# A change to a kernel

A Trainium2 kernel in raw Bass. Each change is traced through the code before it is run; then its result is given, and at the end why.

## The inputs

The reference program's inputs, by name, type and shape:

~~~text
x: float32 [8, 512, 256]
ctx_1024: float32 [8, 512, 256]
mask_Bx16xSxS2_ff0: float32 [8, 16, 512, 512]
L0_attn_Wq_amp: float32 [256, 256]
L0_attn_Wk_amp: float32 [256, 256]
L0_attn_Wq_phi: float32 [256, 256]
L0_attn_Wk_phi: float32 [256, 256]
L0_attn_Wv: float32 [256, 256]
L0_attn_Wo: float32 [256, 256]
L0_attn_score_log_scale: float32 [16]
L0_xattn_W_q: float32 [256, 512]
L0_xattn_W_k: float32 [256, 512]
L0_xattn_W_v: float32 [256, 256]
L0_xattn_W_o: float32 [256, 256]
L0_xattn_lambda_q1: float32 [16, 16]
L0_xattn_lambda_k1: float32 [16, 16]
L0_xattn_lambda_q2: float32 [16, 16]
L0_xattn_lambda_k2: float32 [16, 16]
L0_xattn_rms_scale: float32 [16]
L0_ffn_w_router: float32 [256]
L0_ffn_w_block: float32 [256, 256]
~~~

## The kernel

This version passes the check below. Parts that the changes do not touch are left out, as marked.

~~~python
import itertools
from dataclasses import dataclass, field
import numpy as np
from contextlib import ExitStack
import concourse.bass as bass
from concourse import mybir
P = 128
B, S, D, H = 8, 512, 256, 16
DH = D // H
TB = S // P
DC = D // P
F = 2 * DH
TERMS = P // F
VW = DH + 1
HALF = H // 2
BANK = 512
K_SEL = int(S * 0.75)
SELF_EPS, LN_EPS, RMS_EPS = 1e-6, 1e-5, 1e-5
# ... lines 19 to 23 left out
QUADS1, QUADS2 = H // 4, H // 2
# ... lines 25 to 28 left out
SLOTS = G2
FIRST_TURN, TURNS = -2, B + 1
# ... lines 31 to 36 left out
def each(first, step):
    return {first + step * a: a for a in range(TB)}
@dataclass
class Plan:
# ... lines 41 to 86 left out
    def __post_init__(self):
        starts = list(enumerate(self.SELF_START))
# ... lines 89 to 91 left out
        self.SELF_BACK = {start + 8: q for q, start in starts}
        self.CROSS_EVAC = {8 * q + 10: q for q in range(QUADS2 - 1)}
# ... lines 94 to 100 stand in the diff
        uses += [("A", ("qT1", 1, at.T1_LATE[n]), [("q1_stacked", TB + at.T1_LATE[n])]),
                 ("A", ("kT1", 1, at.T1_LATE[n]), [("k1_stacked", TB + at.T1_LATE[n])])]
    if n in at.T1_EARLY:
        uses += [("P", ("qT1", 0, at.T1_EARLY[n]), [("q1_stacked", at.T1_EARLY[n])]),
                 ("P", ("kT1", 0, at.T1_EARLY[n]), [("k1_stacked", at.T1_EARLY[n])])]
# ... lines 106 to 161 left out
PER = dict(
    xT_in=1, x_in=1, ctx_in=1, mask_in0=H, mask_in1=H, out_st=1,
    misc_full=0, scores1=G1, exps1=G1, scores2=G2, exps2=G2, causal=QUADS1 * CAUSAL, pv1=QUADS1 * 3, pv2=G2 // 2,
    oT1_sb=QUADS1, oT2_sb=QUADS2, mask_seen=2 * H,
# ... lines 166 to 204 left out
class Batch:
    def __init__(self, n, reg=None):
        self.n, self.reg, self.exact = n, reg, reg is not None
        self.per = PER_EXACT if self.exact else PER
        self.buf = 0 if self.exact else n % 2
    def back(self, main, exact=1):
        return Batch(self.n - (exact if self.exact else main), self.reg)
    def at(self, n, const=0):
        return self.n * n + const if self.reg is None else self.reg * n + (self.n * n + const)
# ... lines 214 to 216 left out
        self.T, self.X, self.A, self.P = batch(t - 1), batch(t), batch(t + 1), batch(t + 2)
        self.at = PLANS[t] if t in PLANS else STEADY
    def stage(self, name):
        return dict(T=self.T, X=self.X, A=self.A, P=self.P)[name]
MAIN = [Turn(t) for t in range(FIRST_TURN, TURNS)]
# ... lines 222 to 226 left out
        for turn in MAIN:
# ... lines 228 to 252 left out
        self.exact, last = {}, {}
# ... lines 254 to 258 left out
def build(nc, t):
    f32, f16, i32 = mybir.dt.float32, mybir.dt.float16, mybir.dt.int32
    ALU, ACT, AX = mybir.AluOpType, mybir.ActivationFunctionType, mybir.AxisListType
    with ExitStack() as ctx:
        def sb(name, shape, dt=f32):
            return ctx.enter_context(nc.sbuf_tensor(name, [P, *shape], dt))
        def ps(name, words):
            return ctx.enter_context(nc.psum_tensor(name, [P, words], f32))
        sem = {e: ctx.enter_context(nc.semaphore(e)) for e in (*PER, *ROUND, "s_k", "s_q", "c_k", "c_q", "above", "flag_sum", "flag_pe", "flag")}
        stag_out = [ctx.enter_context(nc.semaphore(f"stag_out{r}")) for r in range(4)]
        st_in = [ctx.enter_context(nc.semaphore(f"st_in{r}")) for r in range(4)]
# ... lines 270 to 275 stand in the diff
        w_v1, w_o1 = sb("w_v1", [DC, D]), sb("w_o1", [DC, D])
        w_q2, w_k2 = sb("w_q2", [DC, 2 * D]), sb("w_k2", [DC, 2 * D])
        w_v2, w_o2, w_ffn = sb("w_v2", [DC, D]), sb("w_o2", [DC, D]), sb("w_ffn", [DC, D])
        w_route = sb("w_route", [D])
        ident, ident16 = sb("ident", [P]), sb("ident16", [P], f16)
# ... lines 281 to 286 left out
        xT, x_tok, ctxT = sb("xT", [DC, S]), sb("x_tok", [2, TB, D]), sb("ctxT", [DC, S])
        mask_t = sb("mask_t", [2, 2 * S])
        work = sb("work", [3, TB, 2 * D])
        sp, tt, sn = (work[:, i] for i in range(3))
# ... lines 291 to 296 left out
        vals1, vals2 = sb("vals1", [TB, H, VW]), sb("vals2", [TB, H, VW])
        ex = sb("ex", [RING2 + RING1, 2 * BANK])
        lam_in = ex[:, 0, :].rearrange("p (n d) -> p n d", d=D)
        w_new = [ex[:, 2 + i, :].rearrange("p (c n) -> p c n", c=DC) for i in range(2)]
        lam_prod = ex[:, 1, 0:2 * D].rearrange("p (n d) -> p n d", d=D)
        oT = sb("oT", [2, S])
        den1, rden1 = sb("den1", [QUADS1, TB, 4]), sb("rden1", [TB, 4])
        att1, att2, att_T = sb("att1", [TB, D]), sb("att2", [TB, D]), sb("att_T", [DC, S])
        xT2 = sb("xT2", [DC, S])
        y = sb("y", [TB, D])
        st6, mv, rstd = sb("st6", [3, TB, 6]), sb("mv", [3, TB, 2]), sb("rstd", [3, TB])
# ... lines 308 to 321 left out
        psO = [ps("psO0", BANK), ps("psO1", BANK)]
        psM = [ps("psM0", BANK), ps("psM1", BANK)]
        def nth(b, event, k=0):
            n, scale = b.per[event], 16 if event in DMA_EVENTS else 1
            assert -1 <= k < max(n, 1) and (n or k < 0), (event, k)
            return sem[event], b.at(n * scale, ((B * PER[event] if b.exact else 0) + k + 1) * scale)
        def wait(eng, b, event, k=0):
            if b.exact or b.n >= 0:
                eng.wait_ge(*nth(b, event, k))
# ... lines 331 to 333 left out
        def bank(b, use):
            return psM[(BANKS.exact[use][0] if b.exact else BANKS.use[b.n, use]) % 2]
        def bank16(b, use):
            return bank(b, use)[:, :].bitcast(f16)
        def filled(b, use):
            if b.exact:
                return sem["misc_full"], b.at(len(BANKS.exact), BANKS.total + BANKS.exact[use][0] + 1)
# ... lines 341 to 346 stand in the diff
            n, scale = ROUND[event], 16 if event == "c_mask" else 1
            return sem[event], i * (n * scale) + (k + 1) * scale
# ... lines 349 to 375 left out
        def if_needed(eng, body, first=lambda: None):
# ... lines 377 to 386 left out
        def _(sp_):
            def chunks(name):
                return t[name].rearrange("(c p) n -> p c n", p=P)
            def load(dst, src, landed):
                sp_.dma_start(dst, src).then_inc(landed, 16)
            def load_xT(b):
                wait(sp_, b.back(1), "phi_sb", TB - 1)
                wait(sp_, b.back(1), "v1_sb", 1)
                sp_.dma_start(xT[:], t["xT"][b.at(1)].rearrange("(c p) s -> p c s", p=P)).then_inc(sem["xT_in"], 16)
            def load_x(b):
                wait(sp_, b.back(2), "y2", 1)
                sp_.dma_start(x_tok[:, b.buf], t["x"][b.at(1)].rearrange("(a p) d -> p a d", p=P)
                              ).then_inc(sem["x_in"], 16)
            def load_ctx(b):
# ... lines 401 to 406 stand in the diff
                    wait(sp_, b, "mask_seen", n - 2)
                else:
                    wait(sp_, b.back(1), "mask_seen", 2 * H - 2 + n)
                sp_.dma_start(mask_t[:, n % 2, :], rows[:, (n % 2) * 2 * S:(n % 2 + 1) * 2 * S]
                              ).then_inc(sem[f"mask_in{n % 2}"], 16)
            def send2(b, name, half, j):
                use = (name, half, j)
                r, k = BANKS.sent[b.n, use]
                wait(sp_, b, name + "_split", 2 * half + j)
                if k > 1:
                    sp_.wait_ge(st_in[r], 16 * TERMS * (k - 1))
# ... lines 418 to 420 left out
            def stack2(b, name, half, j):
# ... lines 422 to 424 left out
                sp_.wait_ge(stag_out[r], 16 * k)
                wait(sp_, b.back(1), "scores2", G2 // 2 * (half + 1) - 1)
                for part in range(2):
                    for term in terms[part]:
                        row = j * (P // 2) + term * DH
                        sp_.dma_start(st[row:row + DH, half * HALF:(half + 1) * HALF, :],
                                      scratch[r, part].rearrange("(h d) s -> d h s", h=HALF)).then_inc(st_in[r], 16)
# ... lines 432 to 440 left out
            for i, name in enumerate(("xW_q", "xW_k")):
                sp_.dma_start(w_new[i], chunks(name)).then_inc(w_in, 16)
# ... lines 443 to 448 left out
            for turn in MAIN:
                T, X, A, P_, at = turn.T, turn.X, turn.A, turn.P, turn.at
                for n in range(SLOTS):
# ... lines 452 to 463 left out
                    if A is not None and n in at.K2_EARLY:
                        send2(A, "k2", 0, at.K2_EARLY[n])
                    if A is not None and n in at.Q2_EARLY:
                        send2(A, "q2", 0, at.Q2_EARLY[n])
                    if n in at.SCANS:
                        m = at.SCANS.index(n) + 2
                        if m < 2 * H and X is not None:
# ... lines 471 to 476 stand in the diff
                        load_ctx(A)
                    if P_ is not None and P_.n + 1 < B and n == at.LOAD_XT:
                        load_xT(Batch(P_.n + 1))
            def again(b):
                def mask_round(i, c, qb, r):
                    sp_.wait_ge(*nth_in_round(i, "c_z", -1))
# ... lines 483 to 490 left out
        def _(pool):
            nc.gpsimd.memset(tt[:, :, :], 1.0).then_inc(pool_const, 1)
            nc.gpsimd.memset(minus_half[:], -0.5).then_inc(pool_const, 1)
            for vals in (vals1, vals2):
                nc.gpsimd.memset(vals[:, :, :, DH:VW], 1.0).then_inc(pool_const, 1)
            pool.wait_ge(pool_const, 4)
            nc.gpsimd.affine_select(out=ident[:], in_=tt[:, 0, 0:P], compare_op=ALU.is_equal, fill=0.0, base=0,
                                    pattern=[[-1, P]], channel_multiplier=1).then_inc(pool_const, 1)
            nc.gpsimd.affine_select(out=tie[:], in_=tt[:, 0, 0:P], compare_op=ALU.is_gt, fill=0.0, base=0,
                                    pattern=[[-1, P]], channel_multiplier=1).then_inc(pool_const, 1)
# ... lines 501 to 515 stand in the diff
                nc.gpsimd.tensor_tensor(sp[:, a, :], sp[:, a, :], tt[:, a, :], ALU.add).then_inc(sem["softplus"], 1)
                wait(pool, b, "softplus", a)
                nc.gpsimd.tensor_tensor(tt[:, a, :], sp[:, a, :], sp[:, a, :], ALU.mult).then_inc(sem["sq1"], 1)
            def scale_amplitudes(b):
                wait(pool, b, "rs_scaled")
                for a in range(TB):
                    v = sp[:, a, :].rearrange("p (g d) -> p g d", d=DH)
                    nc.gpsimd.tensor_tensor(v, v, rs[:, a, :].unsqueeze(2).broadcast_to((P, 2 * H, DH)), ALU.mult
                                            ).then_inc(sem["amp_n"], 1)
            def rotate(b, a):
# ... lines 526 to 531 stand in the diff
                tile = ex1(g)
                wait(pool, b, "exps1", g)
# ... lines 534 to 541 left out
            def squares(b):
                if not b.exact:
                    wait(pool, b, "o2_diff", 0)
                wait(pool, b.back(1), "out_st")
                nc.gpsimd.tensor_tensor(y[:], att2[:], att2[:], ALU.mult).then_inc(sem["o2_sq"], 1)
            def layer_norm_rstd(b, n):
                wait(pool, b, f"aggr{n}", TB - 1)
                hold(pool, b)
                nc.gpsimd.tensor_scalar(rstd[:, n - 1, :], mv[:, n - 1, :, 1], LN_EPS, None, ALU.add
                                        ).then_inc(sem[f"ln{n}_var"], 1)
                wait(pool, b, f"ln{n}_var")
                nc.gpsimd.tensor_tensor(rstd[:, n - 1, :], rstd[:, n - 1, :], minus_half[:], ALU.pow
                                        ).then_inc(sem[f"ln{n}_rstd"], 1)
            def normalise(b, n, event):
                for a in range(TB):
                    wait(pool, b, f"ln{n}_rstd")
                    hold(pool, b)
                    nc.gpsimd.tensor_scalar(y[:, a, :], y[:, a, :], mv[:, n - 1, a, 0:1], rstd[:, n - 1, a:a + 1],
# ... lines 560 to 581 stand in the diff
                    if P_ is not None and n == at.ROTATE_AT:
# ... lines 583 to 590 stand in the diff
                scale_amplitudes(b)
                for a in range(TB):
                    rotate(b, a)
                layer_norm_rstd(b, 1)
                pool.wait_ge(sem["c_out"], b.reg * (H * TB) + H * TB)
                squares(b)
                layer_norm_rstd(b, 2)
                normalise(b, 2, "x2")
                layer_norm_rstd(b, 3)
                normalise(b, 3, "out")
                store(b)
                wait(pool, b, "out_st")
# ... lines 603 to 608 stand in the diff
                pool.wait_ge(sem["above"], 1)
                for a in range(TB):
# ... lines 611 to 614 left out
        def _(act):
# ... lines 616 to 621 left out
            nc.scalar.activation(head_scale[:], head_scale[:], ACT.Exp).then_inc(act_const, 1)
            act.wait_ge(pool_const, POOL_CONST)
# ... lines 624 to 629 stand in the diff
                wait(act, b, ln_event)
                nc.scalar.activation(out, out, ACT.Exp, scale=-0.5).then_inc(sem[event], 1)
            def self_exps(b, g):
# ... lines 633 to 635 left out
                else:
                    wait(act, b.back(1), "pv1", value_set(G1 + g - RING1))
                nc.scalar.activation(ex1(g), pair(b, 1, g)[:, :], ACT.Exp, scale=1.0).then_inc(sem["exps1"], 1)
            def cross_exps(b, g):
# ... lines 640 to 642 left out
                else:
                    wait(act, b.back(1), "pv2", (G2 + g - RING2) // 2)
# ... lines 645 to 654 left out
            def log_part(b, a):
                act.wait_ge(*filled(b, ("amp", a)))
                if b.exact:
                    wait(act, b.back(1), "k1_stacked", TB - 1)
                else:
                    wait(act, b.back(1), "lo1", 2 * TB + 2 * a + 1)
# ... lines 661 to 665 left out
            def phases(b):
                table("sin_tanh")
                halves = [slice(0, 2), slice(2, TB)]
                for i, h in enumerate(halves):
                    wait(act, b, "phi_sb", 2 * i + 1)
                    nc.scalar.activation(sn[:, h, :], sn[:, h, :], ACT.Tanh).then_inc(sem["tanh"], 1)
                for i, h in enumerate(halves):
                    wait(act, b, "tanh", i)
                    wait(act, b, "ss1", 2 * i + 1)
                    nc.scalar.activation(tt[:, h, :], sn[:, h, :], ACT.Sin, scale=PI_IN).then_inc(sem["sin"], 1)
                for i, h in enumerate(halves):
                    wait(act, b, "sin", i)
                    nc.scalar.activation(sn[:, h, :], sn[:, h, :], ACT.Sin, scale=PI_IN / 2).then_inc(sem["half_sin"], 1)
                table("exp_ln")
            def amplitude_rs(b):
# ... lines 681 to 686 stand in the diff
                    act.wait_ge(*filled(b, ("ffn", p)))
                    nc.scalar.activation(g_t[:, p, :], bank(b, ("ffn", p))[:, :], ACT.Gelu_apprx_tanh
                                         ).then_inc(sem["h_g"], 1)
                table("exp_ln")
            def to_sbuf(b, name, event, dst):
                for c in range(DC):
                    act.wait_ge(*filled(b, (name, c)))
                    nc.scalar.activation(dst[:, c, :], bank(b, (name, c))[:, :], ACT.Copy).then_inc(sem[event], 1)
            def cross_values(b, half):
                act.wait_ge(*filled(b, ("v2", half)))
                nc.scalar.activation(vals2[:, :, half * HALF:(half + 1) * HALF, 0:DH], bank(b, ("v2", half)).rearrange(
                    "p (a h d) -> p a h d", a=TB, d=DH), ACT.Copy).then_inc(sem["v2_sb"], 1)
            def stack_k1(b, half, a):
                act.wait_ge(*filled(b, ("kT1", half, a)))
                nc.scalar.activation(k1_st[:, :, a * P:(a + 1) * P], bank16(b, ("kT1", half, a)).rearrange(
                    "p (h c) -> p h c", h=HALF), ACT.Copy).then_inc(sem["k1_stacked"], 1)
            def body(turn):
                T, X, A, P_, at = turn.T, turn.X, turn.A, turn.P, turn.at
                for n in range(SLOTS):
# ... lines 706 to 711 left out
                    if A is not None and n in at.T1_LATE:
                        stack_k1(A, 1, at.T1_LATE[n])
                    if P_ is not None and n in at.T1_EARLY:
                        stack_k1(P_, 0, at.T1_EARLY[n])
                    if T is not None and n == at.RMS_AT:
# ... lines 717 to 722 stand in the diff
                        cross_values(X, 1)
                    if A is not None and n == at.V2_EARLY:
                        cross_values(A, 0)
                    if P_ is not None and n in at.AMP:
                        log_part(P_, at.AMP[n])
                    if P_ is not None and n == at.RS_AT:
                        amplitude_rs(P_)
# ... lines 730 to 736 stand in the diff
                phases(b)
                amplitude_rs(b)
# ... lines 739 to 750 left out
        def _(dve):
# ... lines 752 to 759 left out
            v.tensor_scalar(head_scale[:], head_scale[:], DH ** -0.5, None, ALU.mult).then_inc(dve_const, 1)
            dve.wait_ge(pool_const, POOL_CONST)
            dve.wait_ge(dve_const, DVE_FIRST + 1)
            def lambda_sums():
                dve.wait_ge(late_in, 16 * N_LATE)
                v.tensor_tensor(lam_prod[:], lam_in[:, 0:4:2, :], lam_in[:, 1:4:2, :], ALU.mult).then_inc(dve_const, 1)
# ... lines 766 to 783 left out
            def layer_norm_stats(b, src, ready, n):
# ... lines 785 to 787 left out
                for a in range(TB):
                    wait(dve, b, f"stats{n}", a)
                    hold(dve, b)
                    v.bn_aggr(mv[:, n - 1, a, :], st6[:, n - 1, a, :]).then_inc(sem[f"aggr{n}"], 1)
# ... lines 792 to 799 left out
            def stack(b, use, event, dst):
                dve.wait_ge(*filled(b, use))
                src = bank16(b, use).rearrange("p (h c) -> p h c", h=HALF)
                v.tensor_copy(dst, src).then_inc(sem[event], 1)
            def amplitudes(b, a):
                if a == 0:
                    wait(dve, b.back(3), "att2")
                if a == 1:
                    wait(dve, b.back(3), "eq", TB - 1)
                    wait(dve, b.back(3), "gt", 2 * TB - 2)
                if a == 2:
                    wait(dve, b.back(3), "y3", TB - 1)
                dve.wait_ge(*filled(b, ("amp", a)))
                wait(dve, b, "abs_x", a)
                v.tensor_scalar(sp[:, a, :], bank(b, ("amp", a))[:, :], 0.0, None, ALU.max).then_inc(sem["relu"], 1)
            def phase_arguments(b, a):
                dve.wait_ge(*filled(b, ("phi", a)))
                v.tensor_copy(sn[:, a, :], bank(b, ("phi", a))[:, :]).then_inc(sem["phi_sb"], 1)
            def cosines(b):
                for i, h in enumerate((slice(0, 2), slice(2, TB))):
                    wait(dve, b, "half_sin", i)
# ... lines 821 to 826 stand in the diff
                    wait(dve, b.back(1), "pv1", QUADS1 * 3 - 1)
                v.tensor_copy(vals1[:, 2 * p:2 * p + 2, :, 0:DH], bank(b, ("v1", p)).rearrange(
                    "p (a h d) -> p a h d", a=2, d=DH)).then_inc(sem["v1_sb"], 1)
# ... lines 830 to 833 left out
            def scale_rs(b):
                wait(dve, b, "rs")
                v.tensor_tensor(rs[:, :, 0:H], rs[:, :, 0:H], head_scale[:].unsqueeze(1).broadcast_to((P, TB, H)),
                                ALU.mult).then_inc(sem["rs_scaled"], 1)
# ... lines 838 to 844 left out
            def split_self(b, half, a):
                n = half * TB + a
                wait(dve, b, "w_cos", a)
# ... lines 848 to 857 left out
                for qk in range(2):
                    src, hi, lo = parts(qk)
                    wait(dve, b, "hi1", 2 * n + qk)
                    v.tensor_tensor(lo, src, hi, ALU.subtract).then_inc(sem["lo1"], 1)
# ... lines 862 to 870 left out
            def split2(b, name, half, j):
# ... lines 872 to 878 left out
                v.tensor_tensor(lo, bank(b, use)[:, :], hi, ALU.subtract).then_inc(sem[name + "_split"], 1)
            def evacuate_self(b, q):
                wait(dve, b, "pv1", 3 * q + 2)
# ... lines 882 to 888 stand in the diff
                if q == 0:
                    wait(dve, b.back(1), "ok1_cnt")
# ... lines 891 to 897 left out
            def cross_output(b, q):
                dve.wait_ge(*filled(b, ("o2T", q)))
# ... lines 900 to 910 left out
            def check_self(b):
                wait(dve, b.back(1), "ok1_acc")
                check_den(b, 1, den1[:].rearrange("p q a r -> p (q a r)"), ok_s[:])
            def cross_reciprocals(b):
# ... lines 915 to 920 left out
                wait(dve, b.back(1), "ok2_acc")
                check_den(b, 2, dens, ok_t.rearrange("p (a h) -> p a h", a=TB))
            def differential(b):
                wait(dve, b, "rden2_lam")
                num = o2[:, :, :, 0:DH]
                v.tensor_tensor(num, num, rden2.rearrange("p a h j -> p a (h j)").unsqueeze(3)
                                .broadcast_to((P, TB, 2 * H, DH)), ALU.mult).then_inc(sem["o2_norm"], 1)
                wait(dve, b, "o2_norm")
# ... lines 929 to 934 stand in the diff
                                ).then_inc(sem["o2_ms"], 1)
            def rms_norm(b):
                a4 = att2[:].rearrange("p a (h d) -> p a h d", d=DH)
                wait(dve, b, "rms_r")
                v.tensor_tensor(a4, a4, ms2.unsqueeze(3).broadcast_to((P, TB, H, DH)), ALU.mult
                                ).then_inc(sem["att2"], 1)
# ... lines 941 to 945 left out
            def to_sbuf(b, name, event, dst):
                for c in range(DC):
                    dve.wait_ge(*filled(b, (name, c)))
                    v.tensor_copy(dst[:, c, :], bank(b, (name, c))[:, :]).then_inc(sem[event], 1)
            def first_residual(b, p):
                rows = flat(x_tok[:, b.buf, 2 * p:2 * p + 2, :])
                wait(dve, b, "x_in")
                dve.wait_ge(*filled(b, ("wo1", p)))
                v.tensor_tensor(rows, bank(b, ("wo1", p))[:, :], rows, ALU.add).then_inc(sem["y1"], 1)
            def second_residual(b, p):
# ... lines 956 to 961 stand in the diff
                    if a:
                        wait(dve, b, "route", a - 1)
                    v.scalar_tensor_tensor(junk[:, 0:D], y[:, a, :], 1.0, w_route[:], ALU.mult, ALU.mult,
# ... lines 965 to 986 left out
            def select(b):
# ... lines 988 to 995 left out
                v.tensor_scalar(keep[:], sel[:], -1.0, 2.0, ALU.mult, ALU.add).then_inc(sem["keep"], 1)
            def output(b, blocks):
# ... lines 998 to 1000 left out
                g4 = g_t.rearrange("p c (e d) -> p (c e) d", d=D)
                for a in blocks:
                    v.tensor_scalar(g4[:, a, :], g4[:, a, :], sel[:, a:a + 1], None, ALU.mult).then_inc(sem["h_gs"], 1)
                    wait(dve, b, "h_gs", a)
                    v.scalar_tensor_tensor(y[:, a, :], y[:, a, :], keep[:, a:a + 1], g4[:, a, :], ALU.mult, ALU.add
                                           ).then_inc(sem["y3"], 1)
# ... lines 1007 to 1015 stand in the diff
                    if X is not None and n in at.CROSS_EVAC:
                        evacuate_cross(X, at.CROSS_EVAC[n])
                    if A is not None and n in at.SELF_EVAC:
                        evacuate_self(A, at.SELF_EVAC[n])
                    if A is not None and n in at.T1_LATE:
                        stack_self(A, 1, at.T1_LATE[n])
# ... lines 1022 to 1053 left out
                    if P_ is not None and n in at.SPLIT1_EARLY:
                        split_self(P_, 0, at.SPLIT1_EARLY[n])
                    if X is not None and n in at.SCANS:
                        scan_mask(X, at.SCANS.index(n))
                    if T is not None and n == at.LAST_BACK:
# ... lines 1059 to 1070 stand in the diff
                        rank_tokens(T, at.RANK_AT[n])
                    if T is not None and n == at.SELECT_AT:
                        select(T)
                    if T is not None and n in at.OUT_AT:
# ... lines 1075 to 1080 stand in the diff
                        layer_norm_stats(A, x_tok[:, A.buf], [("y1", a // 2) for a in range(TB)], 1)
                    if A is not None and n == at.X1_AT:
                        first_norm(A)
                    if P_ is not None and n in at.SUMS:
                        sum_squares(P_, at.SUMS[n])
# ... lines 1086 to 1095 left out
            wait(dve, Batch(B - 1), "ok1_acc")
            wait(dve, Batch(B - 1), "ok2_acc")
            wait(dve, Batch(B - 1), "bad_acc")
# ... lines 1099 to 1106 left out
            v.tensor_scalar(flag_f[0:1, :], psO[0][0:1, 0:1], FLAGS_FROM, None, ALU.is_gt).then_inc(sem["flag_sum"], 1)
# ... lines 1108 to 1170 left out
            def again(b):
# ... lines 1172 to 1195 left out
                for a in range(TB):
                    for use, part, event in ((("k2", 0, a), slice(H, 2 * H), "k2_split"),
                                             (("q2", 0, a), slice(0, H), "q2_split")):
                        dve.wait_ge(*filled(b, use))
                        for half in range(2):
                            ins = v.tensor_copy(
# ... lines 1202 to 1223 left out
        def _(pe):
            mm = nc.tensor.matmul
            turn_of = itertools.count()
            def claim(b, use):
                if b.exact:
                    k, before = BANKS.exact[use]
                    for event in (before or []):
                        wait(pe, b, *event)
                    for event in ([] if before else BANKS.exact_last[k % 2]):
                        wait(pe, b.back(1), *event)
                else:
                    assert BANKS.use[b.n, use] == next(turn_of), (b.n, use)
                    for event in BANKS.claims[b.n, use]:
                        wait(pe, *event)
# ... lines 1238 to 1246 left out
            def transpose_blocks(b, use, srcs, identity, dt=None):
                out = bank16(b, use) if dt is f16 else bank(b, use)
                for n, src in enumerate(srcs):
                    i = nc.tensor.transpose(out[:, n * P:(n + 1) * P], src, identity)
                i.then_inc(sem["misc_full"], 1)
# ... lines 1252 to 1255 left out
            def out_project(b, name, p, srcT, w):
                claim(b, (name, p))
                for e in range(2):
                    a = 2 * p + e
                    project(b, (name, p), srcT[:, :, a * P:(a + 1) * P], w, D, e * D, last=(e == 1))
            def amplitudes(b, a):
                if a == 0:
# ... lines 1263 to 1268 stand in the diff
            def self_attention_values(b, p):
                out_project(b, "v1", p, xT, w_v1)
# ... lines 1271 to 1286 left out
            def project2(b, name, half, j):
                use, w, srcT = (name, half, j), *((w_k2, ctxT) if name == "k2" else (w_q2, xT2))
                if half == 0 and j == 0:
                    wait(pe, b, *(("ctx_in", 0) if name == "k2" else ("x1T_sb", DC - 1)))
                    if b.n == 0:
                        pe.wait_ge(w_ready, 8)
# ... lines 1293 to 1301 left out
            def untranspose_self(b, q):
                wait(pe, b, "oT1_sb", q)
                claim(b, ("o1T", q))
                transpose_blocks(b, ("o1T", q), [oT[:, 1, a * P:(a + 1) * P] for a in range(TB)], ident[:])
# ... lines 1306 to 1312 stand in the diff
                    half = q // 2
                    wait(pe, b, "q1_stacked", half * TB + TB - 1)
# ... lines 1315 to 1324 left out
            def self_values(b, q, kbs):
                if kbs[0] == 0:
                    if q:
                        wait(pe, b, "oT1_sb", q - 1)
                    else:
                        wait(pe, b.back(1), "oT1_sb", QUADS1 - 1)
                        wait(pe, b, "v1_sb", 1)
                for kb in kbs:
                    wait(pe, b, "causal", q * CAUSAL + {0: 1, 1: 5, 3: 5, 2: 6}[kb])
# ... lines 1334 to 1339 left out
            def cross_group(b, n):
                q, rest = divmod(n, GROUPS2)
                kb, hh = divmod(rest, 2)
# ... lines 1343 to 1349 left out
                for j in range(2):
                    rows = slice(j * (P // 2), (j + 1) * (P // 2))
                    i = mm(pair(b, 2, n)[:, j * BANK:(j + 1) * BANK], k_st[rows, h, kb * P:(kb + 1) * P],
                           q_st[rows, h, :], start=True, stop=True)
                i.then_inc(sem["scores2"], 1)
            def cross_values(b, i):
# ... lines 1356 to 1362 stand in the diff
                    if q % (QUADS2 // 2) == 0:
# ... lines 1364 to 1370 stand in the diff
            def score_row(b):
                for p in range(2):
# ... lines 1373 to 1456 left out
            def exact_values(i, c, r, s, vals):
                pe.wait_ge(*nth_in_round(i, s + "_a"))
                for kb in range(TB):
                    ins = nc.tensor.transpose(psS[0][:, BANK + kb * P:BANK + (kb + 1) * P], probs[:, kb * P:(kb + 1) * P],
# ... lines 1461 to 1463 left out
                for kb in range(TB):
                    ins = mm(psO[0][:, 0:DH], probs_T[:, kb * P:(kb + 1) * P],
# ... lines 1466 to 1468 left out
            def self_round(i, c, qb, r):
                rows = slice(32 * r, 32 * r + 32)
# ... lines 1471 to 1474 left out
            def cross_round(i, c, qb, r):
                rows = slice(32 * r, 32 * r + 32)
                pe.wait_ge(*nth_in_round(i, "c_out", -1))
                for j in range(2):
                    ins = mm(psS[j][:, 0:S], q_cur[rows, :], k_cur[rows, j, :], start=True, stop=True)
# ... lines 1480 to 1559 left out
~~~

## The check

Each version is built for the chip and then run in the instruction-level simulator with its race detector on. The run must end, and the outputs must be finite and agree with the reference within bounds. A version can fail by a data race, a semaphore race, a deadlock, NaN or inf, wrong values, a read of memory that it has not written, or a refusal by the build. The simulator fills memory that was never written with NaN and refuses most reads of bytes that still belong to an earlier tile.

## Change 1, to the kernel above

~~~diff
--- before.py
+++ after.py
@@ -94,7 +94,18 @@
         self.CROSS_BACK = {8 * q + 11: q for q in range(QUADS2 - 1)}
         assert len(self.SCANS) == 2 * H and len(self.SELF_AT) == G1
 STEADY = Plan()
-PLANS = {}
+ALONE = Plan(AMP=each(0, 1), SUMS=each(4, 1), PHI=each(4, 1), V1=(8, 9), RS_AT=8, TRIG_AT=8, ROTATE_AT=9, COS_AT=10,
+             SPLIT1_EARLY={11: 0, 12: 1, 14: 2, 16: 3}, T1_EARLY={13: 0, 15: 1, 17: 2, 18: 3})
+FILL = Plan(SELF_START=(0, 5, 14, 19), SPLIT1_LATE={1: 0, 3: 1, 10: 2, 11: 3}, T1_LATE=each(10, 1), LOAD_X=0, LOAD_CTX=2,
+            K2_EARLY={15: 0, 17: 1}, V2_EARLY=20, PHI=each(14, 2), AMP={23: 0, 24: 1, 25: 2, 26: 3},
+            SUMS={25: 0, 26: 1, 27: 2, 28: 3}, ATT1_AT=28, WO1_AT=(29, 30), STATS1_AT=30, NORM1_AT=30, X1_AT=32, X1T_AT=33,
+            RS_AT=29, TRIG_AT=30, COS_AT=33, ROTATE_AT=32, Q2_EARLY={34: 0, 35: 1}, V1=(36, 37),
+            SPLIT1_EARLY=each(36, 2), T1_EARLY=each(38, 2))
+PLANS = {FIRST_TURN: ALONE, FIRST_TURN + 1: FILL}
+PLANS[B - 1] = Plan(K2_LATE={1: 0, 4: 1}, Q2_LATE={6: 0, 8: 1}, V2_LATE=10, MEAN_AT=9, RMS_AT=11, ATT2_AT=15, WO2_AT=(18, 20),
+                    STATS2_AT=20, NORM2_AT=21, ROUTE_AT=26, X2T_AT=28, SROW_AT=30, FFN_AT=32, GELU_AT=34,
+                    RANK_AT={32: (0,), 33: (1,), 34: (2,), 36: (3,)}, SELECT_AT=37, OUT_AT={38: (0,), 40: (1,), 41: (2,), 42: (3,)},
+                    STATS3_AT=44, NORM3_AT=46)
 def slot_uses(at, n):
     uses = []
     if n in at.T1_LATE:
@@ -270,6 +281,7 @@
         scratch = nc.dram_tensor("scratch", (4, 2, P, S), f16).ap()
         w_in, w_ready = ctx.enter_context(nc.semaphore("w_in")), ctx.enter_context(nc.semaphore("w_ready"))
         amp_in, phi_in, late_in = (ctx.enter_context(nc.semaphore(n)) for n in ("amp_in", "phi_in", "late_in"))
+        out_first = ctx.enter_context(nc.semaphore("out_first"))
         passed = ctx.enter_context(nc.semaphore("passed"))
         dve_const, act_const, pool_const = (ctx.enter_context(nc.semaphore(n)) for n in ("dve_const", "act_const", "pool_const"))
         w_amp, w_phi = sb("w_amp", [DC, 2 * D]), sb("w_phi", [DC, 2 * D])
@@ -341,6 +353,8 @@
             return sem["misc_full"], BANKS.use[b.n, use] + 1
         def buffer(b, use):
             return stag[:, BANKS.job[b.n, use][0] % 4]
+        def cross_side(b, q):
+            return q % 2 if b.n == B - 1 else 0
         def pair(b, side, g):
             return psS[BANKS.group[b.n, side, g][0] % 2]
         def nth_in_round(i, event, k=0):
@@ -401,6 +415,9 @@
                 wait(sp_, b.back(1), "k2_split", b.per["k2_split"] - 1)
                 wait(sp_, b.back(1), "v2_sb", 1)
                 sp_.dma_start(ctxT[:], t["ctxT"][b.at(1)].rearrange("(c p) s -> p c s", p=P)).then_inc(sem["ctx_in"], 16)
+            def first_store(b):
+                wait(sp_, b, "out", 1)
+                sp_.dma_start(t["out"][b.at(1)].rearrange("(a p) d -> p a d", p=P)[:, 0:2, :], y[:, 0:2, :]).then_inc(out_first, 16)
             def load_mask(b, n):
                 rows = t["mask"][b.at(1), n // 2].rearrange("(p a) k -> p (a k)", p=P)
                 if n >= 2:
@@ -471,6 +488,8 @@
                             load_mask(X, m)
                         if m >= 2 * H and A is not None:
                             load_mask(A, m - 2 * H)
+                    if T is not None and T.n == B - 1 and n == at.NORM3_AT:
+                        first_store(T)
                     if A is not None and n == at.LOAD_X:
                         load_x(A)
                     if A is not None and n == at.LOAD_CTX:
@@ -501,15 +520,6 @@
             pool.wait_ge(pool_const, 6)
             nc.gpsimd.tensor_copy(ident16[:], ident[:]).then_inc(pool_const, 1)
             pool.wait_ge(pool_const, POOL_CONST)
-            def order_weights():
-                pool.wait_ge(w_in, 2 * 16)
-                for i, w in enumerate((w_q2, w_k2)):
-                    for c in range(DC):
-                        for half in range(2):
-                            cols = slice(half * D, (half + 1) * D)
-                            nc.gpsimd.tensor_copy(w[:, c, cols].rearrange("p (j h d) -> p j h d", j=2, h=HALF),
-                                                  w_new[i][:, c, cols].rearrange("p (h j d) -> p j h d", j=2, h=HALF)
-                                                  ).then_inc(w_ready, 1)
             def square_amplitudes(b, a):
                 wait(pool, b, "ln_x", a)
                 wait(pool, b, "relu", a)
@@ -526,6 +536,8 @@
                 wait(pool, b, "amp_n", a)
                 wait(pool, b, "sin", a // 2)
                 nc.gpsimd.tensor_tensor(tt[:, a, :], tt[:, a, :], sp[:, a, :], ALU.mult).then_inc(sem["w_sin"], 1)
+                if not b.exact and b.n == 0:
+                    return
                 wait(pool, b, "cos", a // 2)
                 nc.gpsimd.tensor_tensor(sn[:, a, :], sn[:, a, :], sp[:, a, :], ALU.mult).then_inc(sem["w_cos"], 1)
             def causal(b, g):
@@ -560,22 +572,25 @@
                                             ALU.subtract, ALU.mult).then_inc(sem[event], 1)
             def store(b):
                 wait(pool, b, "out", TB - 1)
-                pool.dma_start(t["out"][b.at(1)].rearrange("(a p) d -> p a d", p=P), y[:]).then_inc(sem["out_st"], 16)
+                first = 2 if not b.exact and b.n == B - 1 else 0
+                pool.dma_start(t["out"][b.at(1)].rearrange("(a p) d -> p a d", p=P)[:, first:TB, :], y[:, first:TB, :]).then_inc(sem["out_st"], 16)
             def body(turn):
                 T, A, P_, at = turn.T, turn.A, turn.P, turn.at
                 for n in range(SLOTS):
                     if A is not None and n in at.SELF_AT:
                         causal(A, at.SELF_AT[n])
-                    if T is not None and n == at.MEAN_AT - 2:
+                    if T is not None and T.n < B - 1 and n == at.MEAN_AT - 2:
                         squares(T)
                     if T is not None and n == at.NORM2_AT:
-                        layer_norm_rstd(T, 2)
-                        normalise(T, 2, "x2")
+                        if T.n < B - 1:
+                            layer_norm_rstd(T, 2)
+                            normalise(T, 2, "x2")
                     if P_ is not None and n in at.AMP:
                         square_amplitudes(P_, at.AMP[n])
                     if T is not None and n == at.NORM3_AT:
-                        layer_norm_rstd(T, 3)
-                        normalise(T, 3, "out")
+                        if T.n < B - 1:
+                            layer_norm_rstd(T, 3)
+                            normalise(T, 3, "out")
                         store(T)
                     if A is not None and n == at.NORM1_AT:
                         layer_norm_rstd(A, 1)
@@ -583,8 +598,6 @@
                         scale_amplitudes(P_)
                         for a in range(TB):
                             rotate(P_, a)
-                        if P_.n == 0:
-                            order_weights()
             def again(b):
                 for a in range(TB):
                     square_amplitudes(b, a)
@@ -603,6 +616,7 @@
                 hold(pool, b)
             for turn in MAIN:
                 body(turn)
+            pool.wait_ge(out_first, 16)
             pool.wait_ge(sem["out_st"], 16 * B)
             def first_again():
                 nc.gpsimd.memset(above, 0.0).then_inc(sem["above"], 1)
@@ -624,6 +638,15 @@
             def lambda_exps():
                 act.wait_ge(dve_const, DVE_LAMBDA)
                 nc.scalar.activation(lam_sum[:], lam_sum[:], ACT.Exp).then_inc(act_const, 1)
+            def order_weights():
+                act.wait_ge(w_in, 2 * 16)
+                for i, w in enumerate((w_q2, w_k2)):
+                    for c in range(DC):
+                        for half in range(2):
+                            cols = slice(half * D, (half + 1) * D)
+                            nc.scalar.activation(w[:, c, cols].rearrange("p (j h d) -> p j h d", j=2, h=HALF),
+                                                  w_new[i][:, c, cols].rearrange("p (h j d) -> p j h d", j=2, h=HALF), ACT.Copy
+                                                  ).then_inc(w_ready, 1)
             def rsqrt(b, out, in_, scale, eps, ready, ln_event, event):
                 wait(act, b, *ready)
                 nc.scalar.activation(out, in_, ACT.Ln, bias=eps, scale=scale).then_inc(sem[ln_event], 1)
@@ -681,6 +704,8 @@
                 rsqrt(b, flat(rs[:]), flat(ss[:]), 1.0 / DH, SELF_EPS, ("ss1", TB - 1), "rs_ln", "rs")
             def rms(b):
                 rsqrt(b, flat(ms2), flat(ms2), 1.0 / DH, RMS_EPS, ("o2_ms", 0), "rms_ln", "rms_r")
+            def last_rstd(b, n):
+                rsqrt(b, rstd[:, n - 1, :], mv[:, n - 1, :, 1], 1.0, LN_EPS, (f"aggr{n}", TB - 1), f"ln{n}_var", f"ln{n}_rstd")
             def gelu(b):
                 table("gelu_tanh")
                 for p in range(2):
@@ -717,6 +742,10 @@
                         rms(T)
                     if T is not None and n == at.ATT2_AT:
                         to_sbuf(T, "attT2", "attT2_sb", att_T)
+                    if T is not None and T.n == B - 1 and n == at.NORM2_AT:
+                        last_rstd(T, 2)
+                    if T is not None and T.n == B - 1 and n == at.NORM3_AT:
+                        last_rstd(T, 3)
                     if A is not None and n == at.ATT1_AT:
                         to_sbuf(A, "attT1", "attT1_sb", att_T)
                     if X is not None and n == at.V2_LATE:
@@ -730,7 +759,9 @@
                     if P_ is not None and n == at.TRIG_AT:
                         phases(P_)
                         if P_.n == 0:
-                            lambda_exps()
+                            order_weights()
+                    if turn is MAIN[1] and n == SLOTS - 2:
+                        lambda_exps()
             def again(b):
                 for a in range(TB):
                     log_part(b, a)
@@ -821,6 +852,11 @@
                     v.tensor_tensor(sn[:, h, :], sn[:, h, :], sn[:, h, :], ALU.mult).then_inc(sem["half_sq"], 1)
                     wait(dve, b, "half_sq", i)
                     v.tensor_scalar(sn[:, h, :], sn[:, h, :], -2.0, 1.0, ALU.mult, ALU.add).then_inc(sem["cos"], 1)
+                    if not b.exact and b.n == 0:
+                        wait(dve, b, "cos", i)
+                        for a in range(TB)[h]:
+                            wait(dve, b, "amp_n", a)
+                            v.tensor_tensor(sn[:, a, :], sn[:, a, :], sp[:, a, :], ALU.mult).then_inc(sem["w_cos"], 1)
             def self_attention_values(b, p):
                 dve.wait_ge(*filled(b, ("v1", p)))
                 if not b.exact:
@@ -882,7 +918,7 @@
                 v.tensor_copy(oT[:, 1, :], psO[1][:, :]).then_inc(sem["oT1_sb"], 1)
             def evacuate_cross(b, q):
                 wait(dve, b, "pv2", 4 * q + 3)
-                v.tensor_copy(oT[:, 0, :], psO[0][:, :]).then_inc(sem["oT2_sb"], 1)
+                v.tensor_copy(oT[:, cross_side(b, q), :], psO[cross_side(b, q)][:, :]).then_inc(sem["oT2_sb"], 1)
             def self_output(b, q):
                 dve.wait_ge(*filled(b, ("o1T", q)))
                 o = bank(b, ("o1T", q)).rearrange("p (a r c) -> p a r c", a=TB, r=4)
@@ -929,6 +965,10 @@
                 both = o2[:].rearrange("p a (h j) c -> p a h j c", j=2)
                 v.tensor_tensor(att2[:].rearrange("p a (h d) -> p a h d", d=DH), both[:, :, :, 0, 0:DH],
                                 both[:, :, :, 1, 0:DH], ALU.add).then_inc(sem["o2_diff"], 1)
+            def last_squares(b):
+                wait(dve, b, "o2_diff", 0)
+                wait(dve, b.back(1), "out_st")
+                v.tensor_tensor(y[:], att2[:], att2[:], ALU.mult).then_inc(sem["o2_sq"], 1)
             def mean_squares(b):
                 wait(dve, b, "o2_sq")
                 v.tensor_reduce(ms2, y[:].rearrange("p a (h d) -> p a h d", d=DH), AX.X, ALU.add
@@ -956,6 +996,11 @@
                 dve.wait_ge(*filled(b, ("wo2", p)))
                 v.tensor_tensor(flat(y[:, 2 * p:2 * p + 2, :]), bank(b, ("wo2", p))[:, :],
                                 flat(x_tok[:, b.buf, 2 * p:2 * p + 2, :]), ALU.add).then_inc(sem["y2"], 1)
+            def last_normalise(b, n, event):
+                for a in range(TB):
+                    wait(dve, b, f"ln{n}_rstd")
+                    v.tensor_scalar(y[:, a, :], y[:, a, :], mv[:, n - 1, a, 0:1], rstd[:, n - 1, a:a + 1],
+                                    ALU.subtract, ALU.mult).then_inc(sem[event], 1)
             def route_scores(b):
                 for a in range(TB):
                     wait(dve, b, "x2", a)
@@ -1007,9 +1052,8 @@
             def body(turn):
                 T, X, A, P_, at = turn.T, turn.X, turn.A, turn.P, turn.at
                 for n in range(SLOTS):
-                    if turn is MAIN[0] and n == 41:
+                    if turn is MAIN[1] and n == SLOTS - 2:
                         lambda_sums()
-                    if turn is MAIN[0] and n == SLOTS - 1:
                         lambda_weights()
                     if T is not None and n == at.LAST_BACK - 1:
                         evacuate_cross(T, QUADS2 - 1)
@@ -1059,12 +1103,16 @@
                         cross_reciprocals(T)
                     if T is not None and n == at.LAST_BACK + 1:
                         differential(T)
+                    if T is not None and T.n == B - 1 and n == at.MEAN_AT:
+                        last_squares(T)
                     if T is not None and n == at.MEAN_AT:
                         mean_squares(T)
                     if T is not None and n == at.RMS_AT:
                         rms_norm(T)
                     if T is not None and n == at.STATS2_AT:
                         layer_norm_stats(T, y, [("y2", a // 2) for a in range(TB)], 2)
+                    if T is not None and T.n == B - 1 and n == at.NORM2_AT:
+                        last_normalise(T, 2, "x2")
                     if T is not None and n == at.ROUTE_AT:
                         route_scores(T)
                     if T is not None and n in at.RANK_AT:
@@ -1075,6 +1123,8 @@
                         output(T, at.OUT_AT[n])
                     if T is not None and n == at.STATS3_AT:
                         layer_norm_stats(T, y, [("y3", a) for a in range(TB)], 3)
+                    if T is not None and T.n == B - 1 and n == at.NORM3_AT:
+                        last_normalise(T, 3, "out")
                     if A is not None and n == at.ATT1_AT - 1:
                         check_self(A)
                     if A is not None and n == at.STATS1_AT:
@@ -1263,6 +1313,8 @@
                     wait(pe, b, "xT_in")
                 project_block(b, ("amp", a), xT, a, w_amp, 2 * D)
             def phases(b, a):
+                if a == 0:
+                    wait(pe, b, "xT_in")
                 if b.n == 0 and a == 0:
                     pe.wait_ge(phi_in, 16 * N_PHI)
                 project_block(b, ("phi", a), xT, a, w_phi, 2 * D)
@@ -1306,7 +1358,7 @@
             def untranspose_cross(b, q):
                 wait(pe, b, "oT2_sb", q)
                 claim(b, ("o2T", q))
-                transpose_blocks(b, ("o2T", q), [oT[:, 0, a * P:(a + 1) * P] for a in range(TB)], ident[:])
+                transpose_blocks(b, ("o2T", q), [oT[:, cross_side(b, q), a * P:(a + 1) * P] for a in range(TB)], ident[:])
             def self_group(b, n):
                 q, g = divmod(n, GROUPS1)
                 if g == 0 and q % 2 == 0:
@@ -1356,7 +1408,11 @@
                 q, kb = divmod(i, TB)
                 wait(pe, b, "exps2", 2 * i + 1)
                 if kb == 0:
-                    if q:
+                    if b.n == B - 1 and q == 1:
+                        wait(pe, b, "oT1_sb", QUADS1 - 1)
+                    elif b.n == B - 1 and q:
+                        wait(pe, b, "oT2_sb", q - 2)
+                    elif q:
                         wait(pe, b, "oT2_sb", q - 1)
                     else:
                         wait(pe, b.back(1), "oT2_sb", QUADS2 - 1)
@@ -1364,7 +1420,7 @@
                         wait(pe, b, "v2_sb", q // (QUADS2 // 2))
                 for stream in range(4):
                     hh, j = divmod(stream, 2)
-                    ins = mm(psO[0][32 * stream:32 * stream + VW, :], vals2[:, kb, 2 * q + hh, :],
+                    ins = mm(psO[cross_side(b, q)][32 * stream:32 * stream + VW, :], vals2[:, kb, 2 * q + hh, :],
                              ex2(2 * i + hh)[:, j * BANK:(j + 1) * BANK],
                              start=(kb == 0), stop=(kb == TB - 1), skip_group_check=True)
                 ins.then_inc(sem["pv2"], 1)
~~~

### Trace

1. Inventory, in the order of the diff.
 - Plans: `ALONE` for turn -2, `FILL` for turn -1, and a plan for turn B-1 = 7. Turn 8 keeps `STEADY`.
 - `out_first`: a new semaphore. SP stores `y[:, 0:2]` of batch 7, Pool stores the rest.
 - `cross_side`: batch 7 alternates `psO[0]`/`psO[1]` and `oT[:, 0]`/`oT[:, 1]`.
 - `order_weights`: from Pool to ACT, reading `ex[:, 2:4]`, writing `w_q2`, `w_k2`, incrementing `w_ready`.
 - `rotate`: for batch 0 it returns after `w_sin`. DVE's `cosines` now makes `w_cos`.
 - Batch 7: squares and normalisation go to DVE, the two rstd computations to ACT.
 - Lambda work moves to turn -1, slot SLOTS-2, on DVE and ACT.
 - `phases` on PE gains a wait on `xT_in`. PE's batch 7 cross values get new waits.

2. Which batch meets which plan? In turn t, T is t-1, X is t, A is t+1 and P_ is t+2. Turn 7 therefore has T = 6, X = 7, A = None. The branches on `T.n == B - 1` run in turn 8 under `STEADY`. So `MEAN_AT=9` serves batch 6, whose squares are still on Pool at slot 7. The value of `LAST_BACK` is left out, so its order against slot 9 cannot be checked.

3. Cross side, batch 7. q=0 uses `psO[0]` after `wait(pe, b.back(1), "oT2_sb", QUADS2 - 1)`. q=1 uses `psO[1]` and waits `oT1_sb` at QUADS1-1, the last self evacuation of the same batch. q=2 waits `oT2_sb` 0, and q=7 waits 5, the previous user of side 1. Each wait names the last reader of that bank. For `oT`, DVE writes q after `pv2` 4q+3. PE has by then issued the transpose of q-2, and the Trainium skill states that matmuls complete in program order on TensorE. The last `evacuate_cross(T, 7)` and its transpose both compute side 1. The four streams start at partitions 0, 32, 64 and 96, so their zero regions are separate quadrants. This hunk holds.

4. Split store. `out` for k=1 means two increments of batch 7, so blocks 0 and 1 are finished; Pool waits for k=3 and sends `y[:, 2:TB]`. The byte ranges are disjoint. `out_first` has one DMA of 16, and `pool.wait_ge(out_first, 16)` meets it before Pool goes on. Closed.

5. Batch 7 norms. `last_rstd` issues Ln, waits, then Exp with scale -0.5, which is (var + eps)^-0.5. `LN_EPS` equals `RMS_EPS`, so the bias constant is one already in use. `gelu` ends with `table("exp_ln")`. ACT's increment of `ln2_var` follows `aggr2` of batch 7, far behind Pool's wait for batch 6. DVE's normalise waits `ln{n}_rstd`. `last_squares` keeps both waits of the removed Pool branch, `o2_diff` and `out_st` of batch 6.

6. PHI before AMP in `FILL`. Batch 1 has PHI at 14, 16, 18, 20, AMP at 23 to 26, V1 at 36, 37. The added `xT_in` wait covers the first PHI. `load_xT` for batch 2 waits for `v1_sb` 1 of batch 1, and V1 follows AMP on PE, so the load cannot overwrite `xT` under AMP. DVE writes `sn[:, 0]` at slot 14 after its own late splits at 1, 3, 10, 11. `tt` is guarded in `log_part` by `lo1`. Matching PE order with `slot_uses` rests partly on left-out lines, with an assert behind it.

7. Weights and lambda. `order_weights` makes 2·2·2 = 8 increments; PE waits `w_ready` 8. Later ACT writes to these slots are cross exponents, behind PE's scores and so behind its `w_ready` wait. `lam_in` and `lam_prod` are `ex` slots 0 and 1. ACT passes `dve_const >= DVE_LAMBDA` before any cross exponent of turn 0. The maps `ex1` and `ex2` are left out; the shape `RING2 + RING1` suits ex2 at the front.

8. Batch 0 rotation, turn -2. Before the change, Pool ran for each a: wait `sin`, write `tt[:, a]` with inc `w_sin`; wait `cos`, write `sn[:, a]` with inc `w_cos`. Both came from one engine, on the same partitions, so `w_cos` a followed `w_sin` a.
 Now Pool at slot 9 runs four `amp_n` multiplications, then four `w_sin` multiplications, and returns from each `rotate` early. DVE at slot 10 runs `wait(dve, b, "cos", i)`, then `wait(dve, b, "amp_n", a)`, then the multiplication with inc `w_cos`. None of these waits names `w_sin`.

9. Question: does the consumer wait for Pool's `tt`? `split_self` prints `wait(dve, b, "w_cos", a)`. Trip a=0: `amp_n` reaches 1 and `cos` 1, DVE sets `w_cos` to 1. DVE must pass `amp_n` 4 before leaving `cosines`; at that moment Pool has only just begun `w_sin` 0. `split_self(P_, 0, 0)` at slot 11 finds `w_cos` >= 1 met by DVE's own increments. Trip a=3 at slot 16 is the same: `w_cos` 4 is satisfied while `w_sin` 4 is unconstrained by it.

10. Does the split read `tt`? F = 2·DH, so each head carries a cosine and a sine half, and the sine half after rotation is `tt`. That `log_part` waits for `lo1` of the previous batch before reuse also points to the split reading `tt`. The body of `parts`, lines 848 to 857, is left out; a `w_sin` wait there is not visible, and the diff adds none. On the printed lines, DVE reads `tt[:, 0]` while Pool may still be writing it.

11. Could another chain order it? `sin` comes from ACT before Pool's product, and `half_sin` comes from ACT without waiting for that product. `rs_scaled` and `amp_n` also precede `w_sin`. The Trainium skill describes the engines as independent processors ordered only by semaphores, so Pool's program order gives DVE nothing after `amp_n`. The ordering formerly carried by Pool's `w_cos` has left with the moved instruction.

12. Counts for batches 1 onward remain Pool's. DVE's four `w_cos` come before Pool's batch 1 increments, since batch 1's `log_part` waits on batch 0's `lo1`. No semaphore race follows.

13. Weighing. The stores, bank alternation and moved norms close on quoted lines. The open place is batch 0's `w_sin`: the printed wait no longer covers Pool's write of `tt`. The forecast is a data race on `tt` between Pool's `rotate` and DVE's `split_self`, early in turn -2. The doubt is the left-out part of `split_self`.

Verdict before the run: it fails with a data race (chance of passing: 45 in 100).

### Result

The version passed the check. It also gave the right result on a Trainium2 chip.

## Why change 1 passed

A near version failed with a data race:

~~~text
RaceCondition: Single-core race (core 0)
READ(xT) without proper synchronization with prior op WRITE(xT) that updates xT_in to 32, but this READ only waited on xT_in >= 16. The prior op is SDMA packets on HWDGE queue of SP (qSPDynamicHW) engines 0,1,2,3,4,5,6,7,8,9,10,11,12,13,14,15 (#17 on engine 0).
Prior Instruction I-71 :  SP DMACopy wait:S[v1_sb]>=2 out=[dt.float32@xT_set:[[1024, 128], [512, 2], [1, 512]]] in=[dt.float32@xT_dram_set+131072:[[512, 128], [65536, 2], [1, 512]]] queue=qSPDynamicHW mode=Copy oob_is_err=True cce_op=AluOpType.bypass single_packet=False ant_dge_precooked=True  update:S[xT_in]+=16
[cut]
~~~

From that version to this one (the hunks that bear on the fault; 4 others are left out):

~~~diff
--- before.py
+++ after.py
@@ -1315,4 +1314,6 @@
                 project_block(b, ("amp", a), xT, a, w_amp, 2 * D)
             def phases(b, a):
+                if a == 0:
+                    wait(pe, b, "xT_in")
                 if b.n == 0 and a == 0:
                     pe.wait_ge(phi_in, 16 * N_PHI)
~~~

The easiest place to break was the new order in `FILL`. It gives batch 1 `PHI=each(14, 2)` but `AMP={23: 0, 24: 1, 25: 2, 26: 3}`, so PE reads `xT` for the phase projection nine slots before `amplitudes` reaches its own `wait(pe, b, "xT_in")`.

The line that keeps it right is the same wait, under `if a == 0:`, added to `phases`. For batch 1 it asks for 16 + 16 = 32. PE's later phase projections follow that wait in its own stream.

The near version lacks that wait. Its message names the write as I-71, SP's load waiting `S[v1_sb]>=2` at offset 131072 = 256·512, which is batch 1. The read "only waited on xT_in >= 16", the value for batch 0. The printed part of the message, which is cut, does not name the reader; it is likely PE's first phase matmul of batch 1.

The rule comes from the message: a read that relies on the DMA's own semaphore must be synchronized with the value that the DMA's completion brings. The Trainium skill agrees that only the full increment of 16 means that all data has landed.

The kernel before the change passed with the wait in `amplitudes` alone. `PLANS` was empty there, so every turn used `STEADY`, which likely places amplitudes first; its default slots are not printed.

The trace in hindsight. Step 6 reached the real risk and closed it rightly with "The added `xT_in` wait covers the first PHI".

The forecast went wrong in steps 9 to 11. Step 9 quotes `wait(dve, b, "w_cos", a)`, and step 10 turns the lack of a visible `w_sin` wait into "On the printed lines, DVE reads `tt[:, 0]` while Pool may still be writing it". No printed line of `split_self` shows that read or shows the ordering absent; the verdict assumed both. Step 11 likewise ruled out every other chain from printed waits only.

The printed sign against it was that `rotate` gives the sine product its own event, `then_inc(sem["w_sin"], 1)`, separate from `w_cos`. That is a hint of a separate waiter, not proof. The run reported no race on `tt`; which line orders it is not seen.

Step 9's "Pool has only just begun `w_sin` 0" is also unsupported: `amp_n` reaching 4 bounds Pool's progress only from below.

To carry over. When a new schedule moves a reader of a DMA-loaded buffer ahead of the reader that held the wait, check that the new first reader waits for that batch's own completion value. When an increment moves to another engine, an ordering that no printed line settles is an open question, not a fault.
